# A change to a kernel

A Trainium2 kernel in Tile for eight cores. Each change is traced through the code before it is run; then its result is given, and at the end why.

## The inputs

From the reference program:

~~~python
kernel_name = 'mk_flamingo_gated_d1_seqx_r2_dc914b'
~~~

The reference program's inputs, by name, type and shape, before any split over the cores:

~~~text
x: bfloat16 [4, 2048, 512]
ctx_768: bfloat16 [4, 154, 384]
g_xattn: bfloat16 [1]
g_ffn: bfloat16 [1]
L0_xattn_Wq: bfloat16 [512, 1024]
L0_xattn_Wk: bfloat16 [384, 1024]
L0_xattn_Wv: bfloat16 [384, 1024]
L0_xattn_Wo: bfloat16 [1024, 512]
L0_xattn_bo: bfloat16 [512]
L0_ffn_router_w: bfloat16 [512, 8]
L0_ffn_w1: bfloat16 [8, 512, 2048]
L0_ffn_w2: bfloat16 [8, 2048, 512]
~~~

## The kernel

This version passes the check below.

~~~python
from contextlib import ExitStack
from concourse import mybir, bass
ALU = mybir.AluOpType
ACT = mybir.ActivationFunctionType
AX = mybir.AxisListType
ENG = mybir.EngineType
BF = mybir.dt.bfloat16
F32 = mybir.dt.float32
I32 = mybir.dt.int32
PSUM = bass.MemoryType.PSUM
NT = 8
D = 512
H = 16
KEYS = 154
REM = KEYS - 128
TE = 4
RW = 516
GROUPS = [list(range(8))]
REACH = 60.0
def input_shard_spec():
    eight = ("core_a", "core_b", "hbm")
    return {
        "x": (("core_a", "core_b"), "hbm", None),
        "ctx_768": (("core_a", "core_b"), None, None),
        "L0_ffn_w1": (eight, None, None),
        "L0_ffn_w2": (eight, None, None),
    }
def kernel(tc, ins, outs):
    with tc.manual_schedule():
        _body(tc, ins, outs)
def _body(tc, ins, outs):
    nc = tc.nc
    x = ins["x"][:].rearrange("b s d -> (b s) d")
    ctx = ins["ctx_768"][:].rearrange("b s d -> (b s) d")
    wq, wk, wv, wo = (ins["L0_xattn_W" + c][:] for c in "qkvo")
    bo = ins["L0_xattn_bo"][:]
    rw = ins["L0_ffn_router_w"][:]
    w1 = ins["L0_ffn_w1"][:].rearrange("e d f -> (e d) f")
    w2 = ins["L0_ffn_w2"][:].rearrange("e f d -> (e f) d")
    out = outs[0][:].rearrange("b s d -> (b s) d")
    ag = nc.dram_tensor("ag_rows", [NT * 8 * 128, RW], BF)
    agt = ag[:].rearrange("(t r p) d -> p r t d", t=NT, r=8)
    es = ExitStack()
    const = es.enter_context(tc.tile_pool(name="const", bufs=1))
    work = es.enter_context(tc.tile_pool(name="work", bufs=2))
    early_cm = tc.tile_pool(name="early", bufs=1)
    early = early_cm.__enter__()
    pick_e = const.tile([128, 8, TE], BF, name="pick_e")
    pick_l = const.tile([128, 8, NT - TE], BF, name="pick_l")
    xt = early.tile([128, NT, D], BF, name="xt")
    ctx_s = early.tile([128, 2, 384], BF, name="ctx_s")
    wk_s = early.tile([128, 3, 1024], BF, name="wk_s")
    wq_s = early.tile([128, 4, 1024], BF, name="wq_s")
    wv_s = early.tile([128, 3, 1024], BF, name="wv_s")
    gx = early.tile([128, 2], BF, name="gx")
    bo_s = early.tile([128, D], BF, name="bo_s")
    rw_s = early.tile([128, 4, 8], BF, name="rw_s")
    wo_s = const.tile([128, 8, D], BF, name="wo_s")
    w1_s = const.tile([128, 4, 2048], BF, name="w1_s")
    w2_s = const.tile([128, 16, D], BF, name="w2_s")
    xv = x.rearrange("(t p) d -> p t d", p=128)
    wqv = wq.rearrange("(k p) n -> p k n", p=128)
    pid = nc.vector.partition_id()
    nc.scalar.preload_act_table_set("natural_log_exp_and_others")
    diff = early.tile([128, 128], BF, name="diff")
    nc.gpsimd.iota(diff[:], pattern=[[1, 128]], base=0, channel_multiplier=-1,
                   allow_small_or_imprecise_dtypes=True)
    nc.sync.dma_start(out=ctx_s[:, 0], in_=ctx[0:128])
    nc.scalar.dma_start(out=xt[:, 0:2], in_=xv[:, 0:2])
    nc.sync.dma_start(out=ctx_s[0:REM, 1], in_=ctx[128:KEYS])
    nc.sync.dma_start(out=xt[:, 2:4], in_=xv[:, 2:4])
    nc.sync.dma_start(out=wq_s[:, :, 0:512], in_=wqv[:, :, 0:512])
    nc.sync.dma_start(out=wk_s[:], in_=wk.rearrange("(k p) n -> p k n", p=128))
    nc.sync.dma_start(out=wq_s[:, :, 512:1024], in_=wqv[:, :, 512:1024])
    nc.sync.dma_start(out=xt[:, 4:8], in_=xv[:, 4:8])
    nc.sync.dma_start(out=wv_s[:], in_=wv.rearrange("(k p) n -> p k n", p=128))
    nc.sync.dma_start(out=wo_s[:], in_=wo.rearrange("(k p) n -> p k n", p=128))
    nc.sync.dma_start(out=w1_s[:], in_=w1.rearrange("(k p) f -> p k f", p=128))
    nc.sync.dma_start(out=w2_s[:], in_=w2.rearrange("(k p) d -> p k d", p=128))
    eps = const.tile([128, 1], F32, name="eps")
    nc.gpsimd.memset(eps[:], 1e-5)
    ident = const.tile([128, 128], BF, name="ident")
    nc.vector.tensor_scalar(ident[:], diff[:], 0.0, None, ALU.is_equal)
    kr = const.tile([128, 8, 64], BF, name="kr")
    nc.gpsimd.memset(kr[:], 0.0)
    nc.gpsimd.dma_start(out=gx[:, 0:1], in_=ins["g_xattn"][:].rearrange("(o f) -> o f", o=1).to_broadcast([128, 1]))
    nc.gpsimd.dma_start(out=gx[:, 1:2], in_=ins["g_ffn"][:].rearrange("(o f) -> o f", o=1).to_broadcast([128, 1]))
    nc.gpsimd.dma_start(out=bo_s[:], in_=bo.rearrange("(o d) -> o d", o=1).to_broadcast([128, D]))
    nc.gpsimd.dma_start(out=rw_s[:], in_=rw.rearrange("(k p) e -> p k e", p=128))
    ones = const.tile([128, 128], BF, name="ones")
    nc.gpsimd.memset(ones[:], 1.0)
    vr = const.tile([128, 4, 4, 65], BF, name="vr")
    nc.gpsimd.memset(vr[:], 0.0)
    for j in range(4):
        nc.gpsimd.memset(vr[32 * j:32 * j + REM, :, j, 64:65], 1.0)
    vm = const.tile([128, H, 65], BF, name="vm")
    nc.gpsimd.memset(vm[:, :, 64:65], 1.0)
    halves = early.tile([128, 2], BF, name="halves")
    nc.gpsimd.memset(halves[:], 0.0)
    nc.gpsimd.memset(halves[0:64, 0:1], 1.0)
    nc.gpsimd.memset(halves[64:128, 1:2], 1.0)
    big = early.tile([128, 2], BF, name="big")
    nc.gpsimd.memset(big[:], 0.0)
    nmt = const.tile([128, NT * 128], BF, name="nmt")
    nc.gpsimd.memset(nmt[:], 0.0)
    bo_t = early.tile([128, D], F32, name="bo_t")
    ht = early.tile([128, 4, NT * 128], BF, name="ht")
    xb = const.tile([128, NT, D], F32, name="xb")
    qt = const.tile([128, 8, NT * 128], BF, name="qt")
    kt = const.tile([128, 8, KEYS], BF, name="kt")
    ctxt = early.tile([128, 3, KEYS], BF, name="ctxt")
    x1 = [const.tile([128, D], BF, name=f"x1_{t}") for t in range(NT)]
    auxb = const.tile([128, NT, 4], BF, name="auxb")
    pick = const.tile([128, NT], BF, name="pick")
    mk_e = const.tile([128, 8, NT], BF, name="mk_e")
    nc.gpsimd.memset(mk_e[:], 0.0)
    es1 = ExitStack()
    cc = es1.enter_context(tc.collective(replica_groups=GROUPS, shared_outs=[ag[:], pick_e[:], pick_l[:]], sems=4))
    s_pick, s_row = (cc.sems[0], cc.sems[1]), (cc.sems[2], cc.sems[3])
    def rstd_of(mv, rstd, tag):
        n = mv.shape[1]
        ln = work.tile([128, n, 1], F32, name="ln", tag="ln" + tag)
        nc.scalar.activation(ln[:], mv[:, :, 1:2], ACT.Ln, bias=eps[:])
        nc.scalar.activation(rstd, ln[:], ACT.Exp, scale=-0.5)
    def moments(src, mv, tag):
        st = work.tile([128, 6], F32, name="st", tag="st" + tag, bufs=4)
        nc.vector.bn_stats(st[:], src)
        nc.vector.bn_aggr(mv, st[:])
    psa = ExitStack()
    ps1 = psa.enter_context(tc.tile_pool(name="ps_one", bufs=2, space=PSUM))
    pss = psa.enter_context(tc.tile_pool(name="ps_s", bufs=2, space=PSUM))
    pst = psa.enter_context(tc.tile_pool(name="ps_st", bufs=2, space=PSUM))
    mv1 = early.tile([128, NT, 2], F32, name="mv1")
    rs1 = early.tile([128, NT, 1], F32, name="rs1")
    hbs = {}
    def norm_stats(t0, between=lambda: None):
        moments(xt[:, t0], mv1[:, t0], "a")
        between()
        moments(xt[:, t0 + 1], mv1[:, t0 + 1], "a")
        rstd_of(mv1[:, t0:t0 + 2], rs1[:, t0:t0 + 2], "a")
    def norm_apply(t):
        hb = early.tile([128, D], BF, name="hb", bufs=4)
        nc.vector.tensor_scalar(hb[:], xt[:, t], mv1[:, t, 0:1], rs1[:, t], ALU.subtract, ALU.mult)
        hbs[t] = hb
    def norm_turn(t, copy=nc.vector.tensor_copy):
        tp = ps1.tile([128, 4, 128], BF, name="tp", tag="one")
        for k in range(4):
            nc.tensor.transpose(tp[:, k], hbs[t][:, k * 128:(k + 1) * 128], ident[:])
        copy(ht[:, :, t * 128:(t + 1) * 128], tp[:])
    def queries(ch, m, copy):
        qp = (pss.tile([128, D], F32, name="qp", tag="sp") if m % 2 else
              ps1.tile([128, D], F32, name="qp", tag="one"))
        for k in range(4):
            nc.tensor.matmul(qp[:], lhsT=wq_s[:, k, m * 128:(m + 1) * 128],
                             rhs=ht[:, k, ch * 512:(ch + 1) * 512], start=(k == 0), stop=(k == 3))
        copy(qt[:, m, ch * 512:(ch + 1) * 512], qp[:])
    def keys(m0, n):
        kp = pst.tile([128, n, KEYS], F32, name="kp", tag="st")
        for m in range(m0, m0 + n):
            for k in range(3):
                nc.tensor.matmul(kp[:, m - m0], lhsT=wk_s[:, k, m * 128:(m + 1) * 128], rhs=ctxt[:, k],
                                 start=(k == 0), stop=(k == 2))
        nc.scalar.copy(kt[:, m0:m0 + n], kp[:])
        nc.gpsimd.tensor_copy(kr[0:64, m0:m0 + n, 0:REM], kt[0:64, m0:m0 + n, 128:KEYS])
        nc.gpsimd.tensor_copy(kr[64:128, m0:m0 + n, 32:32 + REM], kt[64:128, m0:m0 + n, 128:KEYS])
    def vals(c, copy):
        vp = pst.tile([128, 2, D], F32, name="vp", tag="st")
        for k in range(3):
            nc.tensor.matmul(vp[:, 0], lhsT=ctxt[:, k, 0:128], rhs=wv_s[:, k, c * 512:(c + 1) * 512],
                             start=(k == 0), stop=(k == 2))
        for k in range(3):
            for j in range(4):
                nc.tensor.matmul(vp[32 * j:32 * j + REM, 1], lhsT=ctxt[:, k, 128:KEYS],
                                 rhs=wv_s[:, k, c * 512:(c + 1) * 512], start=(k == 0), stop=(k == 2),
                                 tile_position=(0, 32 * j))
        nc.scalar.copy(vm[:, 8 * c:8 * c + 8, 0:64], vp[:, 0].rearrange("p (h d) -> p h d", d=64))
        for j in range(4):
            copy(
                vr[32 * j:32 * j + REM, 2 * c:2 * c + 2, j, 0:64],
                vp[32 * j:32 * j + REM, 1].rearrange("p (g j d) -> p g j d", g=2, j=4)[:, :, j])
    gs = early.tile([128, 8, 128], BF, name="gs")
    nc.gpsimd.memset(gs[:], 0.0)
    ku = early.tile([128, 8, KEYS], BF, name="ku")
    def gram():
        gp = pst.tile([128, 8, 128], F32, name="gram", tag="st")
        for m in range(8):
            for k in range(4):
                w = wq_s[:, k, m * 128:(m + 1) * 128]
                nc.tensor.matmul(gp[:, m], lhsT=w, rhs=w, start=(k == 0), stop=(k == 3))
        for b in range(2):
            r = slice(64 * b, 64 * b + 64)
            nc.scalar.copy(gs[r, :, r], gp[r, :, r])
    def gram_keys(m0, n):
        up = pst.tile([128, n, KEYS], F32, name="up", tag="st")
        for m in range(m0, m0 + n):
            nc.tensor.matmul(up[:, m - m0], lhsT=gs[:, m], rhs=kt[:, m], start=True, stop=True)
        nc.vector.tensor_tensor(ku[:, m0:m0 + n], up[:], kt[:, m0:m0 + n], ALU.mult)
    lens = []
    def lengths(m0, n):
        if m0 == 0:
            lens.append(pss.tile([128, 2, 8, 2], F32, name="sq", tag="sp"))
        sq = lens[0]
        for m in range(m0, m0 + n):
            nc.tensor.matmul(sq[:, 0, m], lhsT=ku[:, m, 0:128], rhs=halves[:], start=True, stop=True)
            nc.tensor.matmul(sq[0:REM, 1, m], lhsT=ku[:, m, 128:KEYS], rhs=halves[:], start=True, stop=True)
        if m0 + n == 8:
            nc.vector.tensor_reduce(big[:, 0:1], sq[:, 0].rearrange("p m b -> p (m b)"), AX.X, ALU.max)
            nc.vector.tensor_reduce(big[0:REM, 1:2], sq[0:REM, 1].rearrange("p m b -> p (m b)"), AX.X, ALU.max)
    wide = const.tile([1, 1], I32, name="wide")
    def compare():
        bt = pss.tile([1, 2, 128], BF, name="bt", tag="sp")
        for i in range(2):
            nc.tensor.transpose(bt[:, i], big[:, i:i + 1], ident[:])
        top = early.tile([1, 1], F32, name="top")
        nc.vector.tensor_reduce(top[:], bt[:].rearrange("o i p -> o (i p)"), AX.X, ALU.max)
        nc.vector.tensor_single_scalar(wide[:], top[:], (REACH * 8.0) ** 2 / D, op=ALU.is_ge)
    def warm(n):
        wp = pss.tile([128, D], F32, name="warm", tag="sp")
        for _ in range(n):
            nc.tensor.matmul(wp[:, 0:384], lhsT=ident[:], rhs=ctx_s[:, 0], start=True, stop=True)
    norm_stats(0)
    for k in range(3):
        cp = ps1.tile([128, KEYS], BF, name="cp", tag="one")
        nc.tensor.transpose(cp[:, 0:128], ctx_s[:, 0, k * 128:(k + 1) * 128], ident[:])
        nc.tensor.transpose(cp[:, 128:KEYS], ctx_s[0:REM, 1, k * 128:(k + 1) * 128], ident[0:REM, 0:REM])
        nc.scalar.copy(ctxt[:, k], cp[:])
    warm(5)
    def apply_first():
        norm_apply(0)
        norm_apply(1)
    norm_stats(2, apply_first)
    norm_apply(2)
    norm_apply(3)
    norm_turn(0, nc.scalar.copy)
    norm_turn(1, nc.scalar.copy)
    warm(5)
    norm_turn(2, nc.scalar.copy)
    norm_turn(3)
    slot_f = const.tile([128, 768], F32, name="slot_f")
    slot_b = const.tile([64, 256], BF, name="slot_b")
    slotp = const.tile([128, NT], F32, name="slotp")
    erev = const.tile([128, 4, 8], F32, name="erev")
    nc.gpsimd.iota(slot_f[:], pattern=[[1, 768]], base=0, channel_multiplier=0,
                   allow_small_or_imprecise_dtypes=True)
    nc.gpsimd.iota(slot_b[:], pattern=[[1, 256]], base=0, channel_multiplier=0,
                   allow_small_or_imprecise_dtypes=True)
    nc.gpsimd.iota(slotp[:], pattern=[[128, NT]], base=0, channel_multiplier=1,
                   allow_small_or_imprecise_dtypes=True)
    nc.gpsimd.iota(erev[:], pattern=[[0, 4], [-1, 8]], base=8, channel_multiplier=0,
                   allow_small_or_imprecise_dtypes=True)
    ci = const.tile([128, 4], I32, name="ci")
    nc.gpsimd.iota(ci[:, 0:1], pattern=[[0, 1]], base=0, channel_multiplier=1)
    sel_m = const.tile([128, 8, 128], BF, name="sel_m")
    nc.gpsimd.tensor_scalar(
        sel_m[0:64], ident[0:64, 0:16:2].unsqueeze(2).to_broadcast([64, 8, 128]), -1.0, None, ALU.mult)
    nc.gpsimd.tensor_scalar(
        sel_m[64:128], ident[64:128, 65:80:2].unsqueeze(2).to_broadcast([64, 8, 128]), -1.0, None, ALU.mult)
    sel_r = const.tile([128, 8, 2, 32], BF, name="sel_r")
    nc.gpsimd.memset(sel_r[:], 0.0)
    nc.gpsimd.tensor_scalar(
        sel_r[0:64, :, :, 0:REM],
        ident[0:64, 0:16].rearrange("p (a b) -> p a b", b=2).unsqueeze(3).to_broadcast([64, 8, 2, REM]),
        -1.0, None, ALU.mult)
    nm = const.tile([128, 128], BF, name="nm")
    def row_max(t):
        tsl = slice(t * 128, (t + 1) * 128)
        nc.vector.memset(nm[:], 0.0)
        for h0, n in ((0, 6), (6, 6), (12, 4)):
            sp = pst.tile([128, 2, 512], F32, name="sp", tag="st")
            for i in range(n):
                h = h0 + i
                b, j = i % 2, i // 2
                r = 64 * (h % 2)
                nc.tensor.matmul(sp[:, b, j * KEYS:(j + 1) * KEYS], lhsT=qt[r:r + 64, h // 2, tsl],
                                 rhs=kt[r:r + 64, h // 2], start=True, stop=True)
            nc.vector.tensor_reduce(
                nm[:, h0:h0 + n].rearrange("p (j b) -> p b j", b=2),
                sp[:, :, 0:(n // 2) * KEYS].rearrange("p b (j s) -> p b j s", s=KEYS),
                AX.X, ALU.max)
        nc.vector.tensor_copy(nm[:, 64:80], nm[:, 0:16])
        np_ = ps1.tile([128, 128], BF, name="np_", tag="one")
        nc.tensor.transpose(np_[:], nm[:], ident[:])
        nc.vector.tensor_copy(nmt[:, tsl], np_[:])
    def guard(ch):
        with tc.If(flag > 0):
            for t in range(4 * ch, 4 * ch + 4):
                row_max(t)
            for j in range(8):
                probs(ch, j, True)
            for gg in range(2):
                probs_rem(ch, gg, True)
    pt = [[None] * 8, [None] * 8]
    pr = [[None] * 2, [None] * 2]
    pools = {}
    def probs(ch, j, less_max=False):
        csl = slice(ch * 512, (ch + 1) * 512)
        sp = pst.tile([128, 2, 512], F32, name="stp", tag="st")
        for b in range(2):
            r = 64 * b
            nc.tensor.matmul(sp[:, b], lhsT=kt[r:r + 64, j, 0:128], rhs=qt[r:r + 64, j, csl],
                             start=True, stop=not less_max)
        for b in range(2):
            r = 64 * b
            if less_max:
                nc.tensor.matmul(sp[:, b], lhsT=sel_m[r:r + 64, j], rhs=nmt[r:r + 64, csl],
                                 start=False, stop=True)
        if not less_max:
            pt[ch][j] = pools["att"].tile([128, 2, 512], BF, name="pt", bufs=16)
        nc.scalar.activation(pt[ch][j][:], sp[:], ACT.Exp, scale=0.125)
    def probs_rem(ch, gg, less_max=False):
        csl = slice(ch * 512, (ch + 1) * 512)
        sp = pst.tile([128, 2, 512], F32, name="srp", tag="st")
        for i in range(2):
            for b in range(2):
                pair = 2 * (2 * gg + i) + b
                nc.tensor.matmul(sp[64 * b:64 * b + 64, i], lhsT=kr[:, pair], rhs=qt[:, pair, csl],
                                 start=True, stop=not less_max)
            for b in range(2):
                pair = 2 * (2 * gg + i) + b
                if less_max:
                    nc.tensor.matmul(sp[64 * b:64 * b + 64, i], lhsT=sel_r[:, pair].rearrange("p a b -> p (a b)"),
                                     rhs=nmt[:, csl], start=False, stop=True)
        if not less_max:
            pr[ch][gg] = pools["att"].tile([128, 2, 512], BF, name="pr", bufs=4)
        nc.scalar.activation(pr[ch][gg][:], sp[:], ACT.Exp, scale=0.125)
    o_sb, ots, x1ts, sts = {}, {}, {}, {}
    def values(t, pool, tag, g0, n):
        ch = t // 4
        lsl = slice((t % 4) * 128, (t % 4 + 1) * 128)
        if g0 == 0:
            o_sb[t] = pools["att"].tile([128, H, 64], BF, name="o_s", bufs=2)
        av = pool.tile([128, n, 512], F32, name="av", tag=tag)
        for i in range(n):
            g = g0 + i
            nc.tensor.matmul(av[:, i, 0:260], lhsT=pr[ch][g // 2][:, g % 2, lsl],
                             rhs=vr[:, g].rearrange("p j d -> p (j d)"), start=True, stop=False,
                             skip_group_check=True)
            for jj in range(4):
                h = 4 * g + jj
                nc.tensor.matmul(av[:, i, jj * 65:(jj + 1) * 65], lhsT=pt[ch][h // 2][:, h % 2, lsl],
                                 rhs=vm[:, h], start=False, stop=(jj == 3), skip_group_check=True)
        avv = av[:, :, 0:260].rearrange("p i (j d) -> p i j d", d=65)
        rec = work.tile([128, n, 4, 1], F32, name="rec")
        nc.vector.reciprocal(rec[:], avv[:, :, :, 64:65])
        nc.vector.tensor_tensor(
            o_sb[t][:, 4 * g0:4 * g0 + 4 * n].rearrange("p (i j) d -> p i j d", i=n), avv[:, :, :, 0:64],
            rec[:].to_broadcast([128, n, 4, 64]), ALU.mult)
    def turn(t, op_, first=lambda: None):
        for m in range(8):
            nc.tensor.transpose(op_[:, m], o_sb[t][:, 2 * m:2 * m + 2].rearrange("p h d -> p (h d)"), ident[:])
        first()
        ot = pools["att"].tile([128, 8, 128], BF, name="ot", bufs=2)
        nc.scalar.copy(ot[:], op_[:])
        ots[t] = ot
    def project(t, hook=lambda m: None):
        wp = ps1.tile([128, D], F32, name="wp", tag="one")
        for m in range(8):
            nc.tensor.matmul(wp[:], lhsT=ots[t][:, m], rhs=wo_s[:, m], start=(m == 0), stop=(m == 7))
            hook(m)
        nc.vector.scalar_tensor_tensor(x1[t][:], wp[:], tg[:, 0:1], xb[:, t], ALU.mult, ALU.add)
    row_inc = [0, 0]
    def send_row(t):
        row_inc[t >= TE] += cc.remote_dma_broadcast_einops(
            agt[:, :, t, 0:D], x1[t][:], remote_sem=s_row[t >= TE], repeat="R p f -> S p R f")
    def spread(t):
        moments(x1[t][:], mv2[:, t], "b")
    def scale(t):
        rstd_of(mv2[:, t:t + 1], aux[:, t:t + 1, 2:3], "b")
    mv2 = const.tile([128, NT, 2], F32, name="mv2")
    aux = const.tile([128, NT, 4], F32, name="aux")
    lg = const.tile([128, NT, 8], F32, name="lg")
    nc.gpsimd.memset(auxb[:], 0.0)
    def turn_x1(t, xp):
        for k in range(4):
            nc.tensor.transpose(xp[:, k], x1[t][:, k * 128:(k + 1) * 128], ident[:])
        x1t = pools["att"].tile([128, 4, 128], BF, name="x1t", bufs=2)
        nc.scalar.copy(x1t[:], xp[:])
        x1ts[t] = x1t
    def route(t):
        lp = ps1.tile([128, 8], F32, name="lp", tag="one")
        for q in range(8):
            nc.tensor.matmul(lp[:], lhsT=x1ts[t][:, q % 4], rhs=rwh[:, q // 4, q % 4],
                             start=(q == 0), stop=(q == 7))
        nc.vector.tensor_scalar(lg[:, t], lp[:], aux[:, t, 2:3], None, ALU.mult)
    def choose(t0, n, pick_in, sem):
        ts = slice(t0, t0 + n)
        lm = work.tile([128, n, 1], F32, name="lm")
        nc.vector.tensor_reduce(lm[:], lg[:, ts], AX.X, ALU.max)
        ld = work.tile([128, n, 8], F32, name="ld")
        nc.vector.tensor_tensor(ld[:], lg[:, ts], lm[:].to_broadcast([128, n, 8]), ALU.subtract)
        eq = work.tile([128, n, 8], F32, name="eq")
        nc.vector.scalar_tensor_tensor(eq[:], ld[:], 0.0, erev[:, 0:n], ALU.is_ge, ALU.mult)
        nc.vector.tensor_reduce(pick[:, ts].unsqueeze(2), eq[:], AX.X, ALU.max)
        ex = work.tile([128, n, 8], F32, name="ex")
        nc.scalar.activation(ex[:], ld[:], ACT.Exp)
        inc = cc.remote_dma_broadcast_einops(
            pick_in[:], pick[:, ts], remote_sem=sem, repeat="R p f -> S p R f")
        sm = work.tile([128, n, 1], F32, name="sm")
        nc.vector.tensor_reduce(sm[:], ex[:], AX.X, ALU.add)
        nc.vector.reciprocal(sm[:], sm[:])
        nc.vector.tensor_copy(auxb[:, ts, 1:2], mv2[:, ts, 0:1])
        nc.vector.tensor_copy(auxb[:, ts, 2:3], aux[:, ts, 2:3])
        nc.vector.tensor_scalar(auxb[:, ts, 0:1], sm[:], tg[:, 1:2], None, ALU.mult)
        return inc
    def send_aux(t0, n):
        row_inc[t0 >= TE] += cc.remote_dma_broadcast_einops(
            agt[:, :, t0:t0 + n, D:RW], auxb[:, t0:t0 + n], remote_sem=s_row[t0 >= TE],
            repeat="R p t f -> S p R t f")
    tg = const.tile([128, 2], F32, name="tg")
    att_cm = tc.tile_pool(name="att", bufs=2, side="right")
    pools["att"] = att_cm.__enter__()
    def small_consts():
        nc.vector.tensor_scalar(tg[:], gx[:], 30.0, None, ALU.min)
        nc.scalar.activation(tg[:], tg[:], ACT.Exp, scale=2.0)
        yield
        nc.vector.tensor_scalar(tg[:], tg[:], 1.0, None, ALU.add)
        nc.vector.reciprocal(tg[:], tg[:])
        nc.vector.tensor_scalar(tg[:], tg[:], -2.0, 1.0, ALU.mult, ALU.add)
        nc.vector.tensor_scalar(bo_t[:], bo_s[:], tg[:, 0:1], None, ALU.mult)
        for t in range(NT):
            nc.gpsimd.tensor_tensor(xb[:, t], xt[:, t], bo_t[:], ALU.add)
        yield
        rm = pss.tile([128, 8], F32, name="rm", tag="sp")
        for k in range(4):
            nc.tensor.matmul(rm[:], lhsT=ones[:], rhs=rw_s[:, k], start=(k == 0), stop=(k == 3))
        rmean = work.tile([128, 8], F32, name="rmean", bufs=1)
        nc.vector.tensor_scalar(rmean[:], rm[:], 1.0 / D, None, ALU.mult)
        rwc = work.tile([128, 4, 8], F32, name="rwc", bufs=1)
        nc.vector.tensor_tensor(rwc[:], rw_s[:], rmean[:].unsqueeze(1).to_broadcast([128, 4, 8]), ALU.subtract)
        nc.vector.tensor_copy(rwh[:, 0], rwc[:])
        nc.vector.tensor_tensor(rwh[:, 1], rwc[:], rwh[:, 0], ALU.subtract)
        yield
        nc.vector.tensor_scalar(uinc[:], diff[:], 0.0, None, ALU.is_ge)
        nc.vector.tensor_scalar(uexc[:], diff[:], 0.0, None, ALU.is_gt)
        yield
        nc.vector.tensor_scalar(sup[:], diff[:], 1.0, None, ALU.is_equal)
        nc.vector.tensor_tensor(step[:], ident[:], sup[:], ALU.subtract)
        yield
        nc.vector.tensor_single_scalar(ci[:, 1:2], ci[:, 0:1], 63, op=ALU.bitwise_and)
        nc.vector.tensor_single_scalar(ci[:, 2:3], ci[:, 1:2], 3, op=ALU.arith_shift_right)
        nc.vector.tensor_single_scalar(ci[:, 3:4], ci[:, 0:1], 7, op=ALU.bitwise_and)
        cf = const.tile([128, 4], F32, name="cf")
        nc.vector.tensor_copy(cf[:], ci[:])
        nc.vector.tensor_copy(wcol[:, 0:1], cf[:, 1:2])
        nc.vector.tensor_scalar(wcol[:, 1:2], cf[:, 3:4], 8.0, cf[:, 2:3], ALU.mult, ALU.add)
        yield
    rwh = const.tile([128, 2, 4, 8], BF, name="rwh")
    uinc = const.tile([128, 128], BF, name="uinc")
    uexc = const.tile([128, 128], BF, name="uexc")
    sup = const.tile([128, 128], BF, name="sup")
    step = const.tile([128, 128], BF, name="step")
    wcol = const.tile([128, 2], BF, name="wcol")
    steps = small_consts()
    dve, act = nc.vector.tensor_copy, nc.scalar.copy
    queries(0, 0, act)
    queries(0, 1, dve)
    keys(0, 3)
    queries(0, 2, act)
    norm_stats(4)
    keys(3, 3)
    queries(0, 3, dve)
    keys(6, 2)
    norm_apply(4)
    norm_apply(5)
    probs(0, 0)
    queries(0, 4, dve)
    probs(0, 1)
    norm_turn(4)
    queries(0, 5, act)
    norm_stats(6)
    probs(0, 2)
    norm_turn(5)
    queries(0, 6, dve)
    norm_apply(6)
    norm_apply(7)
    probs(0, 3)
    queries(0, 7, dve)
    norm_turn(6)
    norm_turn(7)
    probs(0, 4)
    queries(1, 0, dve)
    probs(0, 5)
    gram()
    probs(0, 6)
    queries(1, 1, dve)
    probs(0, 7)
    mine = const.tile([128, 1], F32, name="mine")
    nc.vector.tensor_copy(mine[:], erev[:, 0, bass.ds(pid, 1)])
    is_mine = const.tile([128, 8], F32, name="is_mine")
    nc.vector.tensor_scalar(is_mine[:], erev[:, 0], mine[:], None, ALU.is_equal)
    is_prior = const.tile([128, 8], F32, name="is_prior")
    nc.vector.tensor_scalar(is_prior[:], erev[:, 0], mine[:], None, ALU.is_gt)
    queries(1, 2, dve)
    gram_keys(0, 3)
    next(steps)
    queries(1, 3, act)
    gram_keys(3, 3)
    next(steps)
    vals(0, act)
    gram_keys(6, 2)
    next(steps)
    queries(1, 4, dve)
    lengths(0, 4)
    for _ in steps:
        pass
    queries(1, 5, dve)
    lengths(4, 4)
    vals(1, act)
    compare()
    queries(1, 6, dve)
    dw = pss.tile([128, 2], F32, name="dw", tag="sp")
    nc.tensor.matmul(dw[:], lhsT=step[:], rhs=wcol[:], start=True, stop=True)
    nc.vector.tensor_copy(wcol[:], dw[:])
    probs_rem(0, 0)
    probs_rem(0, 1)
    flag = nc.values_load(wide[:], engines=[ENG.PE, ENG.DVE, ENG.Activation], min_val=0, max_val=1)
    queries(1, 7, dve)
    def one(name, shape, dtype):
        return ps1.tile(shape, dtype, name=name, tag="one")
    def side(name, shape, dtype):
        return pss.tile(shape, dtype, name=name, tag="sp")
    guard(0)
    early_cm.__exit__(None, None, None)
    late = es.enter_context(tc.tile_pool(name="late", bufs=2, reuse_waits="tile"))
    def find(mk, cols, tag, n, order, compare_slots, places, got, between=()):
        tot = side("tot", [cols, 1], F32)
        nc.tensor.matmul(tot[:], lhsT=mk, rhs=ones[:, 0:1], start=True, stop=True)
        tots = late.tile([cols, 1], BF, name="tots" + tag, bufs=1)
        nc.vector.tensor_copy(tots[:], tot[:])
        dmk = late.tile([128, cols], BF, name="dmk" + tag, bufs=1)
        nc.vector.tensor_tensor(dmk[:, 1:cols], mk[:, 1:cols], mk[:, 0:cols - 1], ALU.subtract)
        nc.vector.tensor_copy(dmk[:, 0:1], mk[:, 0:1])
        got["tots"] = tots
        yield
        cps = side("cps", [cols, 2], F32)
        nc.tensor.matmul(cps[:, 0:1], lhsT=uexc[0:cols, 0:cols], rhs=tots[:], start=True, stop=True)
        nc.tensor.matmul(cps[:, 1:2], lhsT=sup[0:cols, 0:cols], rhs=tots[:], start=True, stop=True)
        wps = side("wps", [cols, 128], F32)
        nc.tensor.matmul(wps[:], lhsT=dmk[:], rhs=uinc[:], start=True, stop=True)
        col = late.tile([cols, 1], F32, name="col" + tag, bufs=1)
        nc.vector.tensor_copy(col[:], cps[:, 0:1])
        wsb = late.tile([cols, 131], BF, name="wsb" + tag, bufs=1)
        nc.vector.tensor_copy(wsb[:, 128:129], cps[:, 1:2])
        nc.vector.tensor_copy(wsb[:, 129:131], wcol[0:cols])
        past = late.tile([cols, n * 128], BF, name="past" + tag, bufs=1)
        compare_slots[0](past, col)
        nc.vector.tensor_copy(wsb[:, 0:128], wps[:])
        cnt = late.tile([128, n], F32, name="cnt" + tag, bufs=1)
        idx = late.tile([128, 2, n], F32, name="idx" + tag, bufs=1)
        got["idx"] = idx
        for more in compare_slots[1:]:
            more(past, col)
        between = iter(between)
        for a in order:
            yield
            gps = side("gps", [128, 2, 256], F32)
            for u in range(2):
                nc.tensor.matmul(gps[:, u, 0:131], lhsT=past[:, (a + u) * 128:(a + u + 1) * 128], rhs=wsb[:],
                                 start=True, stop=True)
            sl = late.tile([128, 2, 1], F32, name="sl", bufs=2)
            nc.vector.tensor_tensor(sl[:], places[:, a:a + 2].unsqueeze(2), gps[:, :, 128:129], ALU.subtract)
            for more in between:
                more()
                break
            for u in range(2):
                junk = late.tile([128, 128], BF, name="junk")
                nc.vector.tensor_scalar(junk[:], gps[:, u, 0:128], sl[:, u], None, ALU.is_le, ALU.add,
                                        accum_out=cnt[:, a + u:a + u + 1])
            for kind, c in ((0, 130), (1, 129)):
                nc.vector.scalar_tensor_tensor(
                    idx[:, kind, a:a + 2], gps[:, :, c:c + 1].rearrange("p a o -> p (a o)"),
                    128.0, cnt[:, a:a + 2], ALU.mult, ALU.add)
            got[a] = True
    def fetch(rows, idx, n):
        nc.gpsimd.indirect_dma_start(
            out=rows, out_offset=None, in_=ag[0:n], in_offset=bass.IndirectOffsetOnAxis(ap=idx, axis=0))
    def place(rows, idx):
        ins_ = nc.gpsimd.indirect_dma_start(
            out=out, out_offset=bass.IndirectOffsetOnAxis(ap=idx, axis=0), in_=rows, in_offset=None)
        tc.declare_no_dep(ins_.ins, group="scatter", reason="tokens are distinct")
        tc.add_to_no_dep_group("scatter", ins_.ins)
    xg = [late.tile([128, RW], BF, name=f"xg{a}", bufs=1) for a in range(NT)]
    res = [late.tile([128, RW], BF, name=f"res{a}", bufs=1) for a in range(2)]
    early_find = {}
    early_rows = late.tile([128, 2], I32, name="early_rows", bufs=1)
    def find_early():
        nc.vector.tensor_scalar(mk_e[:, :, 0:TE], pick_e[:], mine[:], None, ALU.is_equal)
        yield
        def compare_slots(past, col):
            nc.vector.tensor_scalar(past[:], slot_b[:], col[:], None, ALU.is_ge)
        yield from find(mk_e[:].rearrange("p r t -> p (r t)"), 64, "a", 2, (0,), (compare_slots,), slotp, early_find)
        nc.vector.tensor_single_scalar(early_rows[:], early_find["idx"][:, 0], TE * 1024.0 - 1.0, op=ALU.min)
    c0 = late.tile([128, 1], F32, name="c0", bufs=1)
    chosen = late.tile([128, 64], BF, name="chosen", bufs=1)
    kept = late.tile([128, NT], F32, name="kept", bufs=1)
    wrong = late.tile([1, 1], I32, name="wrong", bufs=1)
    mk = late.tile([128, 128], BF, name="mk", bufs=1)
    i_inc = []
    def fill():
        tots_e = early_find["tots"]
        mke = mk_e[:].rearrange("p r t -> p (r t)")
        cp0 = one("cp0", [128, 1], F32)
        nc.tensor.matmul(cp0[:], lhsT=ones[0:64], rhs=tots_e[:], start=True, stop=True)
        nc.vector.tensor_single_scalar(c0[:], cp0[:], 256.0, op=ALU.min)
        bef_e = late.tile([64, 64], BF, name="bef_e", bufs=1)
        nc.vector.tensor_tensor(bef_e[:], uexc[0:64, 0:64], tots_e[:].to_broadcast([64, 64]), ALU.mult)
        ohx4 = late.tile([128, 8, 8, NT], BF, name="ohx", bufs=1)
        ev = erev[:, 0].unsqueeze(2).unsqueeze(3)
        nc.vector.tensor_tensor(ohx4[:, :, :, 0:TE], pick_e[:].unsqueeze(1).to_broadcast([128, 8, 8, TE]),
                                ev.to_broadcast([128, 8, 8, TE]), ALU.is_equal)
        yield
        rank_e = side("rank_e", [128, 64], F32)
        nc.tensor.matmul(rank_e[:], lhsT=uinc[:], rhs=mke, start=True, stop=False)
        nc.tensor.matmul(rank_e[:], lhsT=ones[0:64], rhs=bef_e[:], start=False, stop=True)
        nc.vector.scalar_tensor_tensor(chosen[:], rank_e[:], 256.5, mke, ALU.is_le, ALU.mult)
        yield
        nc.vector.tensor_tensor(ohx4[:, :, :, TE:NT], pick_l[:].unsqueeze(1).to_broadcast([128, 8, 8, NT - TE]),
                                ev.to_broadcast([128, 8, 8, NT - TE]), ALU.is_equal)
        ohx = ohx4[:].rearrange("p e r t -> p e (r t)")
        yield
        tot = side("tot", [64, 8], F32)
        for e in range(8):
            nc.tensor.matmul(tot[:, e:e + 1], lhsT=ohx[:, e], rhs=ones[:, 0:1], start=True, stop=True)
        tots = late.tile([64, 8], BF, name="tots", bufs=1)
        nc.vector.tensor_copy(tots[:], tot[:])
        yield
        num = side("num", [128, 8], F32)
        nc.tensor.matmul(num[:], lhsT=ones[0:64], rhs=tots[:], start=True, stop=True)
        pos = side("pos", [128, 512], F32)
        nc.tensor.matmul(pos[:], lhsT=uinc[:], rhs=ohx.rearrange("p e c -> p (e c)"), start=True, stop=False,
                         skip_group_check=True)
        for e in range(8):
            nc.tensor.matmul(pos[:, e * 64:(e + 1) * 64], lhsT=tots[:, e:e + 1].to_broadcast([64, 128]),
                             rhs=uexc[0:64, 0:64], start=False, stop=(e == 7), skip_group_check=True)
        free = late.tile([128, 8], F32, name="free", bufs=1)
        nc.vector.tensor_scalar(free[:], num[:], -1.0, 1024.0, ALU.mult, ALU.add)
        own4 = late.tile([128, 8, NT], BF, name="own", bufs=1)
        nc.vector.tensor_scalar(own4[:, :, TE:NT], pick_l[:], mine[:], None, ALU.is_equal)
        nc.vector.tensor_copy(own4[:, :, 0:TE], mk_e[:, :, 0:TE])
        own = own4[:].rearrange("p r t -> p (r t)")
        over = late.tile([128, 8, 64], BF, name="over", bufs=1)
        nc.vector.scalar_tensor_tensor(over[:], pos[:].rearrange("p (e c) -> p e c", e=8), 1024.5, ohx,
                                       ALU.is_ge, ALU.mult)
        dm = late.tile([128, 64], BF, name="dm", bufs=1)
        nc.vector.tensor_reduce(dm[:], over[:].rearrange("p e c -> p c e"), AX.X, ALU.max)
        junk9 = late.tile([128, 8], F32, name="junk9")
        first = late.tile([128, 1], F32, name="first", bufs=1)
        nc.vector.scalar_tensor_tensor(junk9[:], free[:], 0.0, is_prior[:], ALU.max, ALU.mult, accum_out=first[:])
        last = late.tile([128, 1], F32, name="last", bufs=1)
        junk7 = late.tile([128, 8], F32, name="junk7")
        nc.vector.scalar_tensor_tensor(junk7[:], free[:], 0.0, is_mine[:], ALU.max, ALU.mult, accum_out=last[:])
        n_mine = late.tile([128, 1], F32, name="n_mine", bufs=1)
        nc.vector.tensor_scalar(n_mine[:], last[:], -1.0, 1024.0, ALU.mult, ALU.add)
        nc.vector.tensor_tensor(last[:], last[:], first[:], ALU.add)
        junk6 = late.tile([128, 64], BF, name="junk6")
        kc = late.tile([128, 1], BF, name="kc", bufs=1)
        nc.vector.scalar_tensor_tensor(junk6[:], dm[:], 0.5, chosen[:], ALU.is_lt, ALU.mult, accum_out=kc[:])
        yield
        dt = side("dt", [128, 2], F32)
        nc.tensor.matmul(dt[0:64, 0:1], lhsT=dm[:], rhs=ones[:, 0:1], start=True, stop=True)
        nc.tensor.matmul(dt[:, 1:2], lhsT=ones[:], rhs=kc[:], start=True, stop=True)
        dts = late.tile([64, 1], F32, name="dts", bufs=1)
        nc.vector.scalar_tensor_tensor(own, dm[:], 0.5, own, ALU.is_lt, ALU.mult)
        nc.vector.tensor_copy(dts[:], dt[0:64, 0:1])
        bad = late.tile([128, 1], F32, name="bad", bufs=1)
        nc.vector.tensor_scalar(bad[:], dt[:, 1:2], n_mine[:], -768.5, ALU.subtract, ALU.is_lt)
        nc.vector.tensor_scalar(wrong[:], dt[0:1, 1:2], n_mine[0:1], -768.5, ALU.subtract, ALU.is_lt)
        db = late.tile([64, 64], BF, name="db", bufs=1)
        nc.vector.tensor_scalar(db[:], uexc[0:64, 0:64], dts[:], None, ALU.mult)
        nok = late.tile([128, 1], F32, name="nok", bufs=1)
        nc.vector.tensor_single_scalar(nok[:], bad[:], 1.0, op=ALU.subtract)
        yield
        rank = side("rank", [128, 64], F32)
        nc.tensor.matmul(rank[:], lhsT=uinc[:], rhs=dm[:], start=True, stop=False)
        nc.tensor.matmul(rank[:], lhsT=ones[0:64], rhs=db[:], start=False, stop=True)
        nc.vector.scalar_tensor_tensor(mk[:, 0:64], chosen[:], nok[:], own, ALU.mult, ALU.add)
        c0n = late.tile([128, 1], F32, name="c0n", bufs=1)
        nc.vector.tensor_tensor(c0n[:], c0[:], nok[:], ALU.mult)
        after = late.tile([128, 64], BF, name="after", bufs=1)
        nc.vector.scalar_tensor_tensor(after[:], rank[:], first[:], dm[:], ALU.is_gt, ALU.mult)
        nc.vector.scalar_tensor_tensor(mk[:, 64:128], rank[:], last[:], after[:], ALU.is_le, ALU.mult)
        places = late.tile([128, NT], F32, name="places", bufs=1)
        sel = late.tile([128, 2, 2], F32, name="sel", bufs=1)
        def compare_first(past, col):
            col2 = late.tile([128, 1], F32, name="col2", bufs=1)
            nc.vector.tensor_scalar(col2[:], col[:], c0n[:], 768.0, ALU.subtract, ALU.subtract)
            nc.vector.tensor_scalar(past[:, 0:256], slot_f[:, 0:256], col2[:], None, ALU.is_ge)
        def compare_next(past, col):
            nc.vector.tensor_scalar(past[:, 256:512], slot_f[:, 0:256], col[:], None, ALU.is_ge)
        def compare_last(past, col):
            nc.vector.tensor_scalar(past[:, 512:1024], slot_f[:, 256:768], col[:], None, ALU.is_ge)
        def keep_first():
            nc.vector.tensor_scalar(kept[:, 0:2], slotp[:, 0:2], 768.0, n_mine[:], ALU.add, ALU.is_lt)
        def keep_early():
            nc.vector.tensor_tensor(kept[:, 0:2], kept[:, 0:2], sel[:, 0], ALU.max)
        full = {}
        yield
        finder = find(mk[:], 128, "b", NT, (0, 2, 4, 6), (compare_first, compare_next, compare_last), places, full,
                      (keep_first, keep_early))
        rows = late.tile([128, NT], I32, name="rows", bufs=1)
        next(finder)
        nc.vector.tensor_scalar(places[:, 0:2], slotp[:, 0:2], c0n[:], 768.0, ALU.add, ALU.add)
        nc.vector.tensor_scalar(sel[:], slotp[:, 0:2].unsqueeze(1).to_broadcast([128, 2, 2]), c0n[:], 0.0,
                                ALU.add, ALU.is_lt)
        nc.vector.tensor_copy(places[:, 2:NT], slotp[:, 0:6])
        yield
        next(finder)
        yield
        next(finder)
        idx = full["idx"]
        nc.vector.copy_predicated(idx[:, :, 0:2], sel[:].bitcast(I32), early_find["idx"][:])
        nc.vector.tensor_copy(rows[:, 0:2], idx[:, 0, 0:2])
        fetch(res[0][:], rows[:, 0:1], 8192)
        yield
        next(finder)
        nc.vector.tensor_copy(rows[:, 2:4], idx[:, 0, 2:4])
        fetch(xg[2][:], rows[:, 2:3], 8192)
        fetch(res[1][:], rows[:, 1:2], 8192)
        fetch(xg[3][:], rows[:, 3:4], 8192)
        yield
        next(finder)
        yield
        next(finder, None)
        tidx = late.tile([128, NT], I32, name="tidx", bufs=1)
        nc.vector.tensor_copy(tidx[:], idx[:, 1])
        i_inc.append(cc.remote_dma_broadcast_einops(
            ridx[:], tidx[:], remote_sem=s_idx, repeat="R p f -> S p R f"))
        nc.vector.tensor_copy(rows[:, 4:NT], idx[:, 0, 4:NT])
        got_rows.append(rows)
        yield
        nc.vector.tensor_tensor(n_mine[:], n_mine[:], c0n[:], ALU.add)
        nc.vector.tensor_scalar(kept[:, 2:NT], slotp[:, 0:6], n_mine[:], None, ALU.is_lt)
    got_rows = []
    filling = fill()
    for t in range(4):
        values(t, pss, "sp", 0, 1)
        probs(1, 2 * t)
        values(t, pss, "sp", 1, 1)
        probs(1, 2 * t + 1)
        values(t, pss, "sp", 2, 1)
        if t >= 3:
            route(t - 3)
        values(t, pss, "sp", 3, 1)
        if t >= 1:
            project(t - 1)
            send_row(t - 1)
        turn(t, one("op_", [128, 8, 128], BF),
             lambda: turn_x1(0, side("xp", [128, 4, 128], BF)) if t == 2 else None)
        if t == 3:
            turn_x1(1, side("xp", [128, 4, 128], BF))
        if t >= 2:
            spread(t - 2)
            scale(t - 2)
    probs_rem(1, 0)
    probs_rem(1, 1)
    route(1)
    project(3)
    send_row(3)
    turn_x1(2, side("xp", [128, 4, 128], BF))
    guard(1)
    spread(2)
    finding = find_early()
    def find_some(m):
        if m in (2, 5):
            next(finding)
    prepared = {}
    def prepare(a, src, tag=""):
        aux = late.tile([128, 4], F32, name="auxg" + tag, bufs=3)
        nc.vector.tensor_copy(aux[:], src[:, D:RW])
        hb = late.tile([128, D], BF, name="hb2" + tag)
        nc.vector.tensor_scalar(hb[:], src[:, 0:D], aux[:, 1:2], aux[:, 2:3], ALU.subtract, ALU.mult)
        prepared[a] = (aux, hb)
    for t in range(4, NT):
        values(t, pst, "st", 0, 2)
        if t > 4:
            turn_x1(t - 2, side("xp", [128, 4, 128], BF))
        scale(t - 2)
        if t == 6:
            cc.wait_inc(s_pick[0], p_inc, acquire=[pick_e[:]])
            next(finding)
        values(t, pst, "st", 2, 2)
        if t == 5:
            route(3)
            p_inc = choose(0, TE, pick_e, s_pick[0])
            send_aux(0, TE)
        if t > 4:
            project(t - 1, find_some if t == 6 else lambda m: None)
            if t < 7:
                send_row(t - 1)
        if t != 5:
            route(t - 2)
        turn(t, side("op_", [128, 8, 128], BF))
        if t == 7:
            prepare(0, xg[0])
        spread(t - 1)
        if t == 6:
            for _ in finding:
                pass
            cc.wait_inc(s_row[0], row_inc[0], acquire=[ag[0:TE * 1024]])
            for a in range(2):
                fetch(xg[a][:], early_rows[:, a:a + 1], TE * 1024)
    def turn_h(a, to=None, copy=nc.vector.tensor_copy):
        aux, hb = prepared[a]
        tp = side("tp2", [128, 4, 128], BF)
        for k in range(4):
            nc.tensor.transpose(tp[:, k], hb[:, k * 128:(k + 1) * 128], ident[:])
        if to is None:
            h2 = late.tile([128, 4, 128], BF, name="h2")
            prepared[a] = (aux, h2)
            to = h2[:]
        copy(to, tp[:])
    yps = {}
    def up(a, hook):
        _, h2 = prepared[a]
        gl = late.tile([128, 16, 128], BF, name="gl")
        f0 = 0
        for n in (8, 8) if a in (0, 2, 3, 4) else (8, 4, 4):
            hp = pst.tile([128, 8, 128], F32, name="hp", tag="st")
            for f in range(n):
                for k in range(4):
                    nc.tensor.matmul(hp[:, f], lhsT=w1_s[:, k, (f0 + f) * 128:(f0 + f + 1) * 128],
                                     rhs=h2[:, k], start=(k == 0), stop=(k == 3))
                hook(f0 + f)
            nc.scalar.activation(gl[:, f0:f0 + n], hp[:, 0:n], ACT.Gelu_apprx_tanh)
            f0 += n
        return gl
    def down(gl, yp, hook):
        for f in range(16):
            nc.tensor.matmul(yp[:], lhsT=gl[:, f], rhs=w2_s[:, f], start=(f == 0), stop=(f == 15))
            hook(16 + f)
    def idle(i):
        pass
    late_cc = {}
    def last_tokens(i):
        if i == 0:
            route(6)
        if i == 2:
            turn_x1(7, side("xp", [128, 4, 128], BF))
            scale(7)
        if i == 6:
            route(7)
            late_cc["pick"] = choose(TE, NT - TE, pick_l, s_pick[1])
            nc.scalar.preload_act_table_set("gelu_apprx_tanh_and_others")
            send_row(6)
            send_row(7)
            send_aux(TE, NT - TE)
        if i == 9:
            prepare(1, xg[1])
    turn_x1(6, side("xp", [128, 4, 128], BF))
    scale(6)
    next(filling)
    turn_h(0, copy=nc.scalar.copy)
    project(7)
    next(filling)
    spread(7)
    gl = up(0, last_tokens)
    cc.wait_inc(s_pick[1], late_cc["pick"], acquire=[pick_l[:]])
    next(filling)
    next(filling)
    turn_h(1, copy=nc.scalar.copy)
    cc.wait_inc(s_row[1], row_inc[1], acquire=[ag[TE * 1024:]])
    es1.close()
    att_cm.__exit__(None, None, None)
    far = es.enter_context(tc.tile_pool(name="far", bufs=1, side="right", reuse_waits="tile"))
    ridx = far.tile([128, 8, NT], I32, name="ridx")
    yall = [far.tile([128, 8, D], BF, name=f"yall{a}") for a in range(NT)]
    cc = es.enter_context(tc.collective(
        replica_groups=GROUPS, shared_outs=[ridx[:]] + [t[:] for t in yall], sems=9))
    s_idx, s_y = cc.sems[0], cc.sems[1:9]
    y_inc = {}
    def send(a):
        aux, _ = prepared[a]
        gate = late.tile([128, 1], F32, name="gate")
        nc.vector.tensor_tensor(gate[:], res[a][:, D:D + 1] if a < 2 else aux[:, 0:1], kept[:, a:a + 1], ALU.mult)
        yo = late.tile([128, D], BF, name="yo", bufs=3)
        w = D // 2 if a == 0 else D
        y_inc[a] = 0
        for c in range(0, D, w):
            nc.vector.scalar_tensor_tensor(yo[:, c:c + w], yps[a][:, c:c + w], gate[:],
                                           (res[a] if a < 2 else xg[a])[:, c:c + w], ALU.mult, ALU.add)
            y_inc[a] += cc.remote_dma_broadcast_einops(
                yall[a][:, :, c:c + w], yo[:, c:c + w], remote_sem=s_y[a], repeat="R p f -> S p R f")
    def scatter(a, r0, r1):
        if r0 == 0:
            cc.wait_inc(s_y[a], y_inc[a], acquire=[yall[a][:]])
        for r in range(r0, r1):
            place(yall[a][:, r], ridx[:, r, a:a + 1])
    redo = []
    def under(steps, i):
        if i in steps:
            next(filling, None)
        if i == 1:
            redo.append(nc.values_load(wrong[:], engines=[ENG.PE, ENG.Activation, ENG.DVE], min_val=0, max_val=1))
    yps[0] = one("yp", [128, D], F32)
    down(gl, yps[0], lambda i: under((17, 24, 27, 29, 31), i))
    gl = up(1, lambda i: under((4, 8, 11, 14), i))
    with tc.If(redo[0] > 0):
        both = late.tile([128, 4, 256], BF, name="both", bufs=1)
        gl0 = late.tile([128, 16, 128], BF, name="gl0r", bufs=1)
        for a in range(2):
            prepare(a, res[a], "r")
            turn_h(a, both[:, :, a * 128:(a + 1) * 128])
        for f4 in range(4):
            hp = pst.tile([128, 4, 256], F32, name="hpr", tag="st")
            for f in range(4):
                for k in range(4):
                    nc.tensor.matmul(hp[:, f], lhsT=w1_s[:, k, (4 * f4 + f) * 128:(4 * f4 + f + 1) * 128],
                                     rhs=both[:, k], start=(k == 0), stop=(k == 3))
            for a, to in enumerate((gl0, gl)):
                nc.scalar.activation(to[:, 4 * f4:4 * f4 + 4], hp[:, :, a * 128:(a + 1) * 128],
                                     ACT.Gelu_apprx_tanh)
        down(gl0, yps[0], idle)
    rows = got_rows[0]
    for a in (4, 5):
        fetch(xg[a][:], rows[:, a:a + 1], 8192)
    send(0)
    for _ in filling:
        pass
    for a in (6, 7):
        fetch(xg[a][:], rows[:, a:a + 1], 8192)
    def second(i):
        if i == 28:
            prepare(2, xg[2])
            turn_h(2, copy=nc.scalar.copy)
    yps[1] = one("yp", [128, D], F32)
    down(gl, yps[1], second)
    cc.wait_inc(s_idx, i_inc[0], acquire=[ridx[:]])
    done = [0]
    def scatter_to(n):
        while done[0] < n:
            a, r = divmod(done[0], 8)
            m = min(8, r + n - done[0])
            scatter(a, r, m)
            done[0] += m - r
    scatter_to(2)
    send(1)
    for a in range(2, NT):
        def ahead(i):
            if i == 10 and a + 1 < NT:
                prepare(a + 1, xg[a + 1])
                turn_h(a + 1)
        gl = up(a, ahead)
        if a < 5:
            yps[a] = one("yp", [128, D], F32)
            down(gl, yps[a], idle)
            scatter_to(min(9 * a - 8, 8 * a - 3))
            send(a)
        else:
            aux, _ = prepared[a]
            gate = late.tile([128, 1], F32, name="gate")
            nc.vector.tensor_tensor(gate[:], aux[:, 0:1], kept[:, a:a + 1], ALU.mult)
            y_inc[a] = 0
            for half in range(2):
                cs = slice(half * 256, half * 256 + 256)
                yp = one("yph", [128, 256], F32)
                for f in range(16):
                    nc.tensor.matmul(yp[:], lhsT=gl[:, f], rhs=w2_s[:, f, cs], start=(f == 0), stop=(f == 15))
                yo = late.tile([128, 256], BF, name="yoh", bufs=2)
                nc.vector.scalar_tensor_tensor(yo[:], yp[:], gate[:], xg[a][:, cs], ALU.mult, ALU.add)
                scatter_to((34, 43, 52)[a - 5] + 2 * half)
                y_inc[a] += cc.remote_dma_broadcast_einops(
                    yall[a][:, :, cs], yo[:], remote_sem=s_y[a], repeat="R p f -> S p R f")
    scatter_to(64)
    psa.close()
    es.close()
~~~

## The check

Each version is built for the chip and then run in the instruction-level simulator with its race detector on. The run must end, and the outputs must be finite and agree with the reference within bounds. A version can fail by a data race, a semaphore race, a deadlock, NaN or inf, wrong values, a read of memory that it has not written, or a refusal by the build. The simulator fills memory that was never written with NaN and refuses most reads of bytes that still belong to an earlier tile. Tile gives a tile its slot at its first write; tiles of one tag take their slots in the order in which the code first writes them, while other ready work may be reordered; a deadlock over slots is found when the kernel is built.

## Change 1, to the kernel above

~~~diff
--- before.py
+++ after.py
@@ -352,11 +352,16 @@
         ot = pools["att"].tile([128, 8, 128], BF, name="ot", bufs=2)
         nc.scalar.copy(ot[:], op_[:])
         ots[t] = ot
-    def project(t, hook=lambda m: None):
-        wp = ps1.tile([128, D], F32, name="wp", tag="one")
-        for m in range(8):
+    wps = {}
+    def project(t, hook=lambda m: None, m0=0, m1=8):
+        if t not in wps:
+            wps[t] = ps1.tile([128, D], F32, name="wp", tag="one")
+        wp = wps[t]
+        for m in range(m0, m1):
             nc.tensor.matmul(wp[:], lhsT=ots[t][:, m], rhs=wo_s[:, m], start=(m == 0), stop=(m == 7))
             hook(m)
+        if m1 < 8:
+            return
         nc.vector.scalar_tensor_tensor(x1[t][:], wp[:], tg[:, 0:1], xb[:, t], ALU.mult, ALU.add)
     row_inc = [0, 0]
     def send_row(t):
@@ -754,8 +759,7 @@
     probs_rem(1, 0)
     probs_rem(1, 1)
     route(1)
-    project(3)
-    send_row(3)
+    project(3, m1=4)
     turn_x1(2, side("xp", [128, 4, 128], BF))
     guard(1)
     spread(2)
@@ -783,10 +787,9 @@
             route(3)
             p_inc = choose(0, TE, pick_e, s_pick[0])
             send_aux(0, TE)
-        if t > 4:
-            project(t - 1, find_some if t == 6 else lambda m: None)
-            if t < 7:
-                send_row(t - 1)
+        project(t - 1, find_some if t == 6 else lambda m: None, m0=4 if t == 4 else 0)
+        if t < 7:
+            send_row(t - 1)
         if t != 5:
             route(t - 2)
         turn(t, side("op_", [128, 8, 128], BF))
~~~

### Trace

1. The diff in order.
 - Hunk 1: `project` gains `m0`, `m1` and a dict `wps`. Its PSUM tile `wp` (pool `ps1`, tag "one", 2 slots of one bank) is made once per t, the matmuls run over `range(m0, m1)`, and the function returns before the `scalar_tensor_tensor` if `m1 < 8`.
 - Hunk 2: before `guard(1)`, `project(3); send_row(3)` becomes `project(3, m1=4)`.
 - Hunk 3: in the loop over t = 4..7, `project(t - 1, ...)` runs at every t, with `m0=4` at t = 4. `send_row(t - 1)` runs for t < 7, so the send of row 3 moves to t = 4.

2. Does every row still get all eight products exactly once?
 - t = 0, 1, 2: called from the first loop with defaults, m = 0..7, start at 0, stop at 7, then the write of `x1[t]`.
 - t = 3: m = 0..3 with start at m = 0, return. Then at t = 4, `3 in wps` holds, so the same tile gets m = 4..7, stop at 7, and `x1[3]` is written.
 - t = 5, 6, 7 of the loop: `m0=0`, giving rows 4, 5, 6 whole. Row 7 comes from the later `project(7)`.
 The keys of `wps` never repeat except for 3, so no stale tile is reused.

3. The hook. At t = 6 the argument is `find_some`, with `m0=0`, so m = 2 and m = 5 are still met and `finding` advances as before. At t = 4 the conditional expression yields the empty lambda. Nothing changes for the generator.

4. Who overwrites the operands during the pause? The second half reads `ots[3]`, `wo_s`, `xb[:, 3]` and `tg`.
 - `ot` has 2 slots: `ot(2)` and `ot(3)` are the last two. The next, `ot(4)`, is first written in `turn(4)`, which follows the project call at t = 4. By then `ot(2)` is long read, and it is the slot needed.
 - `wo_s`, `xb` and `tg` are const tiles with no writer after setup.
 - `guard(1)` rewrites `nm`, `nmt`, `pt[1]` and `pr[1]`. None of these feeds row 3, which belongs to ch 0.

5. Who reads `x1[3]` early? Between the old and the new place stand `turn_x1(2)` (reads `x1[2]`), `guard(1)`, `spread(2)`, `values(4, ...)` and `scale(2)`, none touching row 3. The first readers are `send_row(3)` right after the new write, `spread(3)` at the end of t = 4, and `turn_x1(3)` at t = 5. All follow in program order and Tile tracks the dependence.

6. The collective count. `send_row(3)` adds to `row_inc[0]` since 3 >= 4 is false. Rows 0, 1, 2 were added in the first loop, row 3 at t = 4 and `send_aux(0, TE)` at t = 5. `cc.wait_inc(s_row[0], row_inc[0], ...)` is built at the end of t = 6. The total equals the former total, and the wait comes after the complete sum. Rows 4 and 5 go to `row_inc[1]` at t = 5, 6; rows 6 and 7 in `last_tokens`. No wait sees a partial sum.

7. The accumulation bits across the pause. `wp` is [128, 512] F32, 2048 bytes, one whole bank. The Trainium skill's PSUM page says a start flag clears the written bits of its own bank and the quadrants it writes. Between the halves the matmuls and transposes write `xp` in `pss`, `sp`, `stp`, `srp` and `av` in `pst`, and `np_` in `ps1`. All are other live tiles, and two live tiles never share a bank. The bits of columns 0..511 stay set, so m = 4 adds onto m = 0..3. The sum order is unchanged. Reads by VectorE or ScalarE in the gap touch other banks, so no collision arises.

8. The tag "one" during the pause. Does anything need more than the one slot left?
 - Sequence of first writes: `lp` of `route(1)`, `wp(3)`, then inside `guard(1)` four `np_` tiles (`row_max(4)` to `row_max(7)`), then `lp` of `route(2)` after the second half.
 - `lp` is freed by the `lg[:, 1]` scale. `np_` number 1 takes that slot and is freed by `nc.vector.tensor_copy(nmt[:, tsl], np_[:])`.
 - `np_` number 2 comes while `wp(3)` is open. If slots were handed out strictly in turn, it would need the slot of `wp(3)`, whose last read stands after the If, and the build would find a cycle.
 - If slots come from a pool of released ones, it takes the slot of `np_` number 1, and likewise for 3 and 4. The description of the slot allocator is of a free pool, filled by a release that depends on each tile's accessors. So one remaining slot serves the four in turn.
 This closes on the free-pool allocation; it is the point most exposed.

9. The If itself. Is a PSUM tile open across a conditional legal? The passing code holds `yps[0]` over `tc.If(redo[0] > 0)`, written before, inside, and read after, in the same tag. Here `wp(3)` is not touched inside, which asks less. PE is in order, so m = 3 completes before the branch body's matmuls and m = 4 after them; the Trainium skill's TensorE page states that MATMULs complete in program order.

10. The tags "sp" and "st" in the gap. `turn_x1(2)` uses one "sp" slot, freed by the `x1t` copy. `values(4)` uses "st" twice, as before. `x1t` has 2 slots: `x1t(2)` is read by `route(2)` at the end of t = 4, after the moved project, and `x1t(3)` comes at t = 5. No new holder appears there.

11. Operand legality and space. No new instruction kind, shape or tile is added, so neither SBUF nor PSUM totals move: `ps1` 2 banks, `pss` 2, `pst` 4, in all 8.

12. Weighing. Values, ordering, collective totals and accumulation bits all come out unchanged. The riskiest new access is the first write of the second `np_` in `guard(1)` while `wp(3)` stays open. The line that frees its slot is `nc.vector.tensor_copy(nmt[:, tsl], np_[:])`, under allocation from released slots. A strict rotation would turn this into a slot deadlock at build, the only competing forecast. The forecast is a pass.

Verdict before the run: it passes the check (chance of passing: 66 in 100).

### Result

The version deadlocked.

~~~text
concourse.bass_interp.DeadlockException: Deadlock detected!
Tile np__1272 (needed by I-1247, BassTileConditionalBlock from kernel.py::285) is waiting for a slot of tag 'one' of pool 'ps_one' (bufs=2); only 1 of that tag's slots is held (by wp_1235), but this control-flow block can't start until as many are free as its body uses.
If the tiles on a line above must be live at the same time, raise bufs= for their tag or give some of them another tag.
Core 0, ins I-1425, InstBNStats from kernel.py::127 deadlocked waiting for instruction I-1247, BassTileConditionalBlock from kernel.py::285 to start in instruction I-1425
Core 0, ins I-1426, InstBNStatsAggregate from kernel.py::128 deadlocked waiting for instruction I-1425, InstBNStats from kernel.py::127 to complete in instruction I-1426
Core 0, ins I-1429, InstMatmult from kernel.py::335 deadlocked waiting for instruction I-1413, InstActivation from kernel.py::325 to complete in instruction I-1429
Core 0, ins I-1429, InstMatmult from kernel.py::335 deadlocked waiting for instruction I-1247, BassTileConditionalBlock from kernel.py::285 to start in instruction I-1429
Core 0, ins I-1429, InstMatmult from kernel.py::335 deadlocked waiting for instruction I-1415, InstMatmult from kernel.py::316 to start in instruction I-1429
Core 0, ins I-1430, InstMatmult from kernel.py::340 deadlocked waiting for instruction I-1361, InstActivation from kernel.py::309 to complete in instruction I-1430
Core 0, ins I-1430, InstMatmult from kernel.py::340 deadlocked waiting for instruction I-1415, InstMatmult from kernel.py::316 to start in instruction I-1430
Core 0, ins I-1430, InstMatmult from kernel.py::340 deadlocked waiting for instruction I-1429, InstMatmult from kernel.py::335 to start in instruction I-1430
Core 0, ins I-1431, InstMatmult from kernel.py::340 deadlocked waiting for instruction I-1361, InstActivation from kernel.py::309 to complete in instruction I-1431
[cut]
~~~

## Trying a fix

The message says that the conditional block of `guard(1)` cannot start: it needs slots of tag "one" for `np_`, only one of the two is held, by `wp`, and the block starts only with as many free as its body uses. `row_max` makes four `np_` tiles in that tag, so the body likely counts for both slots. The line `project(3, m1=4)` leaves `wp` open; its last read stands at t = 4, behind the block, so each waits for the other. Step 8 reuses one slot inside the body, but as many slots as the body uses must be free at the block's entry. A repair has to keep `wp` of row 3 out of tag "one". Tag "sp" suits: `guard` makes no tile there, and `turn_x1(2)` needs only its other slot. The `redo` block, with `yps[0]` open, makes no new tile in tag "one". The message is cut.

~~~diff
--- before.py
+++ after.py
@@ -356,5 +356,6 @@
     def project(t, hook=lambda m: None, m0=0, m1=8):
         if t not in wps:
-            wps[t] = ps1.tile([128, D], F32, name="wp", tag="one")
+            wps[t] = (pss.tile([128, D], F32, name="wp", tag="sp") if t == 3 else
+                      ps1.tile([128, D], F32, name="wp", tag="one"))
         wp = wps[t]
         for m in range(m0, m1):
~~~

With row 3 in "sp", both "one" slots are released before `guard(1)`. While `wp` is open only `xp` of `turn_x1(2)` is new in "sp"; `op_` of `turn(4)` comes after the second half and its read. `wp` fills one 2048-byte bank, as `qp` in that tag does, so PSUM stays at eight banks. The remaining risk is a second fault behind the deadlock, such as the accumulation held across the If; `yps[0]` makes that unlikely. Chance of passing: 88 in 100.

The patched version passed the check.

The pass confirms that taking row 3's `wp` out of tag "one" lets `guard(1)` start, and that the sum held across the If keeps its values in the simulator, though whether `flag` was set there, so that the body ran, is not shown; the patched version was not run on a chip. It cures the fault and keeps the split of `project(3)`. It gives up one "sp" slot until `x1[3]` is written. What the try called likely follows from the message: one of the two slots was free and the block still could not start, so its body counts for both; the four `np_` tiles come from four calls of `row_max`. The try's "has to" is too strict, since the message also allows another tag for `np_`.

## Why change 1 failed

A Tile `If` is scheduled as one unit and can start only when as many slots of a tag are free as its body uses for new tiles, as the message states for `np_`; reuse inside the body comes too late. Before the change, `project(3)` read its `wp` to the end before `guard(1)`, so both slots of tag "one" could come free. The build stops while the instructions are being ordered, so no program exists and nothing reaches a chip.

The trace in hindsight. Step 8 went wrong. It found the right place, then closed it with "So one remaining slot serves the four in turn", assuming that an If, like straight code, needs only one slot free at a time. Setting the need of the whole body in tag "one" against the single slot free at its entry would have exposed the block.

Step 9 took `yps[0]` over `tc.If(redo[0] > 0)` as the precedent. That body's PSUM tiles are `tp2` in "sp" and `hpr` in "st"; it makes none of tag "one", so it shows nothing about a contested tag. It is a precedent for the patched version, whose open `wp` lies in a tag that `guard` does not use. Step 12 named only strict rotation as the way to a deadlock.

To carry over. When a change keeps a tile open across a Tile `If`, compare the slots of its tag that are free at entry with what the whole body uses for new tiles; reuse in turn inside the body does not lower that need to one slot.
